# A change to a kernel

A Trainium2 kernel in raw Bass. Each change is traced through the code before it is run; then its result is given, and at the end why.

## The inputs

From the reference program:

~~~python
kernel_name = 'mk_decoder_preln_d1_seqx_r2_1687d3'
~~~

The reference program's inputs, by name, type and shape:

~~~text
x: float32 [16, 100, 512]
ctx_768: float32 [16, 722, 384]
L0_attn_Wq: float32 [512, 512]
L0_attn_bq: float32 [512]
L0_attn_Wk: float32 [512, 512]
L0_attn_bk: float32 [512]
L0_attn_Wv: float32 [512, 512]
L0_attn_bv: float32 [512]
L0_attn_Wo: float32 [512, 512]
L0_attn_bo: float32 [512]
L0_xattn_q_w: float32 [512, 512]
L0_xattn_q_b: float32 [512]
L0_xattn_kv_w: float32 [384, 1024]
L0_xattn_kv_b: float32 [1024]
L0_xattn_proj_w: float32 [512, 512]
L0_xattn_proj_b: float32 [512]
L0_ffn_gate_w: float32 [8, 512]
L0_ffn_gate_b: float32 [8]
L0_ffn_expert_w: float32 [8, 512, 512]
L0_ffn_expert_b: float32 [8, 512]
~~~

## The kernel

This version passes the check below. Parts that the changes do not touch are left out, as marked.

~~~python
from contextlib import ExitStack
import concourse.bass as bass
import numpy as np
from concourse import mybir
F32 = mybir.dt.float32
F16 = mybir.dt.float16
ALU = mybir.AluOpType
ACT = mybir.ActivationFunctionType
AXIS = mybir.AxisListType
P = 128
B, L, D = 16, 100, 512
LC, DC = 722, 384
H, DH = 16, 32
E = 8
T = B * L
KD, KC = D // P, DC // P
HT = P // DH
CT = 6
CW = 121
LCP = CT * CW
HC = LC // 2
HP = LCP // 2
TT = (T + P - 1) // P
TLAST = T - (TT - 1) * P
WSCALE = 32.0
PSCALE = 1.0 / (WSCALE * WSCALE)
SOFT = PSCALE / float(np.sqrt(DH))
EPS = 1e-5
MASKED = -1e30
BANK = 512
# ... lines 31 to 52 stand in the diff
class Iteration:
    def __init__(self, n, odd, cross=True, prep=True, tail=True):
        self.n, self.odd, self.cross, self.prep, self.tail = n, odd, cross, prep, tail
        self.steps = [[c for c in step if (tail if c in ("TT", "TP") else prep)] for step in STEP_CHUNKS]
        self.order = [c for step in self.steps for c in step]
# ... lines 58 to 60 left out
    def _before(self, which):
        every = [c for step in STEP_CHUNKS for c in step]
        head = self._count([c for c in every if c not in ("TT", "TP")])[which]
        each = self._count(every)[which]
        if isinstance(self.n, int):
            return 0 if self.n < 0 else head if self.n == 0 else (
                2 * head + (min(self.n, B - 1) - 1) * each + (self.n - B + 1 > 0) * self._count(["TT", "TP"])[which])
        return 2 * head + (self.n - 1) * each
    def bank(self, chunk):
        every = sum(len(s) for s in STEP_CHUNKS)
        head = every - 2
        if isinstance(self.n, int):
# ... lines 73 to 76 left out
    def done(self, chunk):
        return self._before(0) + self.order.index(chunk) + 1
    def high_done(self, chunk):
        return self._before(1) + sum(c in SPLIT for c in self.order[:self.order.index(chunk) + 1])
    def all_before(self):
        return self._before(0)
def build_layer(nc, x, ctx, sWq, sbq, sWk, sbk, sWv, sbv, sWo, sbo, cWq, cbq, cWkv, cbkv, cWp, cbp,
                gW, gb, eW, eb, rope, x2_dram, out):
    with ExitStack() as stack:
        def sb(name, shape, dt=F32):
            return stack.enter_context(nc.sbuf_tensor(name, shape, dt))
        def sem(name):
            return stack.enter_context(nc.semaphore(name))
        w_self_all = sb("w_self_all", [P, 4, KD, 2, D], F16)
        w_self = {k: w_self_all[:, i] for i, k in enumerate("qkvo")}
        w_cross = {k: sb(f"w_cross_{k}", [P, KD, 2, D], F16) for k in "qp"}
        w_kv = sb("w_kv", [P, KC, 2, 2 * D], F16)
# ... lines 94 to 98 left out
        b_value = sb("b_value", [P, 2, 2, KD], F16)
# ... lines 100 to 103 left out
        s_out = x_norm
        x_mid = [sb(f"x_mid{i}", [L, D]) for i in range(2)]
        xT = sb("xT", [P, 2, KD, L], F16)
        stats = sb("stats", [P, 6])
        moments = sb("moments", [P, 2])
        shift = sb("shift", [P, 2])
# ... lines 110 to 118 stand in the diff
        s_scT = s_sc.bitcast(F16)
        s_max, s_sum, s_rinv = sb("s_max", [L, H]), sb("s_sum", [L, H]), sb("s_rinv", [L, H])
# ... lines 121 to 130 stand in the diff
        flat32 = arena[:].rearrange("p a h c -> p (a h c)").bitcast(F32)
        psum = stack.enter_context(nc.psum_tensor("psum", [P, 8, BANK], F32))
        score = [psum[:, 2 * i:2 * i + 2] for i in range(2)]
        pT = psum[:, 4:6]
        filler = [psum[:, 6], psum[:, 7]]
        const_loaded, setup_done, ident_done = sem("const_loaded"), sem("setup_done"), sem("ident_done")
        bias_ready_T, bias_done = sem("bias_ready_T"), sem("bias_done")
        raw_loaded = [sem(f"raw_loaded{i}") for i in range(5)]
        raw2_loaded = sem("raw2_loaded")
        wT_ready, wT_high, wT_low = sem("wT_ready"), sem("wT_high"), sem("wT_low")
        w_high, w_low = sem("w_high"), sem("w_low")
        x_loaded, ctx_loaded = sem("x_loaded"), sem("ctx_loaded")
        chunk_ready, chunk_high, chunk_out = sem("chunk_ready"), sem("chunk_high"), sem("chunk_out")
# ... lines 144 to 160 stand in the diff
        def wait_alone(engine, semaphore, value):
            engine.wait_ge(semaphore, value)
            if not isinstance(value, int):
                engine.sem_inc(wait_over, 1)
        def split3(pe, out_ap, pairs):
            last = None
            for i, (a, b) in enumerate(pairs):
                for j, (pa, pb) in enumerate(((0, 0), (0, 1), (1, 0))):
                    last = pe.matmul(out_ap, a(pa), b(pb), start=(i == 0 and j == 0),
                                     stop=(i == len(pairs) - 1 and j == 2))
            return last
# ... lines 172 to 181 left out
        g_raw, g_T, g_bias = x_in[0:E], sb("g_T", [P, 2, KD, E], F16), sb("g_bias", [P, E])
        k_flat = split_k[:].rearrange("p s k c -> p (s k c)").bitcast(F32)
# ... lines 184 to 190 left out
        y_zeroed, g_loaded = sem("y_zeroed"), sem("g_loaded")
        y_loaded = [sem(f"y_loaded{t}") for t in range(TT)]
        e_loaded = [sem(f"e_loaded{i}") for i in range(2)]
        f_bn, f_stats, f_half, f_rstd, f_norm = (sem(n) for n in ("f_bn", "f_stats", "f_half", "f_rstd", "f_norm"))
        f_T, f_high, f_low = sem("f_T"), sem("f_high"), sem("f_low")
        gT_ready, gT_high, gT_low = sem("gT_ready"), sem("gT_high"), sem("gT_low")
        logits_ready, route, g_exp = sem("logits_ready"), sem("route"), sem("g_exp")
        tokT_ready, tokT_out, eb_ready, eb_out = (sem(n) for n in ("tokT_ready", "tokT_out", "eb_ready", "eb_out"))
        e_T, e_high, e_low = sem("e_T"), sem("e_high"), sem("e_low")
        g_now_set, y_ready, y_done, y_stored = (sem(n) for n in ("g_now_set", "y_ready", "y_done", "y_stored"))
        rank_set = sem("rank_set")
# ... lines 202 to 213 left out
        def ffn_sync(sp):
            sp.wait_ge(chunk_out, ALL_CHUNKS)
            sp.wait_ge(x2_stored, 16 * B)
# ... lines 217 to 235 left out
        def pe_expert_T(pe, e, odd, pair, k):
# ... lines 237 to 241 left out
            for o in range(KD):
                last = pe.transpose(psum[:, 4 + k % 2, o * P:(o + 1) * P], raw_e[odd][:, o, k * P:(k + 1) * P], ident[:])
            last.then_inc(e_T, 1)
        def ffn_tensor(pe):
            pe.wait_ge(chunk_out, ALL_CHUNKS)
            pe.wait_ge(g_loaded, 32)
            for k in range(KD):
                last = pe.transpose(psum[:, 7, k * E:(k + 1) * E], g_raw[:, k * P:(k + 1) * P], ident[0:E, 0:E])
            last.then_inc(gT_ready, 1)
            pe.wait_ge(gT_low, 1)
            for t in range(TT):
# ... lines 253 to 255 left out
                for k in range(KD):
                    last = pe.transpose(psum[:, t % 4, k * P:(k + 1) * P], y_norm[t % 2][:, k * P:(k + 1) * P], ident[:])
                last.then_inc(f_T, 1)
# ... lines 259 to 264 left out
            for t in range(TT):
                if t >= 4 and t % 4 == 0:
                    pe.wait_ge(tokT_out, t // 4)
                last = pe.transpose(psum[0:E, 6, (t % 4) * P:(t % 4 + 1) * P], gates[:, t], ident[:])
                if t % 4 == 3 or t == TT - 1:
                    last.then_inc(tokT_ready, 1)
# ... lines 271 to 294 left out
        def ffn_scalar(act):
# ... lines 296 to 298 left out
            for t in range(TT):
                act.wait_ge(f_T, t + 1)
                act.activation(xT3[:, 0, :, t * P:(t + 1) * P], psum[:, t % 4].rearrange("p (k t) -> p k t", k=KD),
                               ACT.Copy).then_inc(f_high, 1)
            def expert_high(e, odd, k):
                act.wait_ge(e_T, KD * e + k + 1)
                act.activation(wT_e[odd][:, k, 0], psum[:, 4 + k % 2], ACT.Copy, scale=WSCALE).then_inc(e_high, 1)
# ... lines 306 to 308 left out
            act.activation(gates, gates, ACT.Exp).then_inc(g_exp, 1)
            for i in range((TT + 3) // 4):
                act.wait_ge(tokT_ready, i + 1)
                n = min(4, TT - 4 * i)
                act.activation(gT_tok[:, 4 * i:4 * i + n].rearrange("e t p -> e (t p)"), psum[0:E, 6, 0:n * P],
                               ACT.Copy).then_inc(tokT_out, 1)
            experts(act, lambda e, odd, pair, more: [expert_high(e + 1, 1 - odd, k) for k in range(KD)] if more else None)
        def ffn_vector(dve):
            dve.wait_ge(chunk_out, ALL_CHUNKS)
# ... lines 318 to 329 left out
            def low(t):
                dve.wait_ge(f_high, t + 1)
                dve.tensor_tensor(xT3[:, 1, :, t * P:(t + 1) * P], psum[:, t % 4].rearrange("p (k t) -> p k t", k=KD),
                                  xT3[:, 0, :, t * P:(t + 1) * P], ALU.subtract).then_inc(f_low, 1)
# ... lines 334 to 342 left out
            def expert_low(e, odd, k):
                dve.wait_ge(e_high, KD * e + k + 1)
                dve.scalar_tensor_tensor(wT_e[odd][:, k, 1], psum[:, 4 + k % 2], WSCALE, wT_e[odd][:, k, 0],
                                         ALU.mult, ALU.subtract).then_inc(e_low, 1)
            done = [0]
            def step(op):
                op.then_inc(route, 1)
                done[0] += 1
                dve.wait_ge(route, done[0])
# ... lines 352 to 382 left out
            for t in range(TT):
                dve.wait_ge(eb_ready, t + 1)
                dve.tensor_tensor(y[:, t], psum[:, 2 + t % 2, 0:D], y[:, t], ALU.add).then_inc(eb_out, 1)
            def expert(e, odd, pair, more):
                dve.wait_ge(y_done, TT * e) if not isinstance(e, int) or e > 0 else None
                dve.tensor_copy(g_now[:, odd], g_scaled[:, :, e]).then_inc(g_now_set, 1)
                dve.wait_ge(g_now_set, e + 1)
                for t in range(TT):
                    dve.wait_ge(y_ready, TT * e + t + 1)
                    dve.scalar_tensor_tensor(y[:, t], psum[:, (t + odd) % 4, 0:D], g_now[:, odd, t:t + 1], y[:, t],
                                             ALU.mult, ALU.add).then_inc(y_done, 1)
# ... lines 394 to 397 left out
        def ffn_gpsimd(pool):
            pool.wait_ge(f_stats, TT)
            pool.tensor_scalar(nmean3[:], moments3[:, :, 0], -1.0, None, ALU.mult).then_inc(f_half, 1)
            pool.tensor_scalar(rstd3[:], moments3[:, :, 1], EPS, None, ALU.add).then_inc(f_half, 1)
            pool.wait_ge(f_half, 2)
            pool.tensor_tensor(rstd3[:], rstd3[:], half[:].to_broadcast([P, TT]), ALU.pow).then_inc(f_rstd, 1)
        def pipeline(engine, body):
            peel_from = B - 3
            body(Iteration(-1, True, cross=False, tail=False))
# ... lines 407 to 410 left out
            for n in range(peel_from, B):
                body(Iteration(n, n % 2 == 1, prep=n < B - 1))
            body(Iteration(B, False, cross=False, prep=False))
# ... lines 414 to 416 left out
        def load_ctx(sp, m):
            full = CT - 1
            sp.dma_start(c_raw[:, 0:full], ctx[m, 0:full * CW].rearrange("(t p) c -> p t c", p=CW))\
              .then_inc(ctx_loaded, 16)
# ... lines 421 to 441 stand in the diff
                    wait_alone(sp, score_ready, H * n)
                wait_alone(sp, chunk_out, it.done(f"CK{2 * KD - 1}"))
# ... lines 444 to 450 stand in the diff
                wait_alone(sp, cq_split, m + 1)
# ... lines 452 to 458 stand in the diff
            for i, b in enumerate((sbq, sbk, cbq, cbkv[0:D], sbv, cbkv[D:2 * D])):
                sp.dma_start(b_rows[KD * i:KD * (i + 1)], b.rearrange("(m p) -> m p", p=P)).then_inc(const_loaded, 16)
            for dst, b in ((b_so, sbo), (b_cp, cbp)):
                sp.dma_start(dst[:], b.partition_broadcast(L)).then_inc(const_loaded, 16)
# ... lines 463 to 468 left out
            load_ctx(sp, 0)
# ... lines 470 to 480 left out
        def pe_chunk(pe, it, name):
            m = it.n + 1
            odd_m = not it.odd
            f = filler[it.bank(name)]
            done = it.done(name)
            if not (isinstance(done, int) and done <= 2):
                pe.wait_ge(chunk_out, done - 2)
            last = None
            kind, i = name[:2], int(name[2:]) if name[2:].isdigit() else 0
            if name in ("X1T", "X2T"):
                pe.wait_ge(norm_done, 2 * m + (1 if name == "X1T" else 2))
                for k in range(KD):
                    last = pe.transpose(f[:, k * L:(k + 1) * L], x_norm[:, k * P:(k + 1) * P], ident[0:L, 0:L])
            elif name in ("SQ", "SK", "CQ"):
                pe.wait_ge(chunk_out, it.done("X2T" if name == "CQ" else "X1T"))
                w = w_cross["q"] if name == "CQ" else w_self[name[1].lower()]
                for o in range(KD):
                    last = split3(pe, f[:, o * L:(o + 1) * L],
                                  [(lambda p, k=k: w[:, k, p, o * P:(o + 1) * P], lambda p, k=k: xT[:, p, k])
                                   for k in range(KD)])
            elif name == "SV":
# ... lines 502 to 531 stand in the diff
            elif name in ("OP", "TP"):
                pe.wait_ge(chunk_out, it.done("OT" if name == "OP" else "TT"))
                w = w_self["o"] if name == "OP" else w_cross["p"]
                last = split3(pe, f[0:L, 0:D], [(lambda p, k=k: oT[:, p, k], lambda p, k=k: w[:, k, p])
                                                for k in range(KD)])
            elif kind == "CX":
                pe.wait_ge(ctx_loaded, 16 * 2 * (m + 1))
                k, hf = i // 2, i % 2
                for j in range(3):
                    last = pe.transpose(f[:, j * CW:(j + 1) * CW], c_raw[:, 3 * hf + j, k * P:(k + 1) * P],
                                        ident[0:CW, 0:CW])
            elif kind == "CK":
                pe.wait_ge(chunk_out, it.done("CX5"))
                o, hf = i // 2, i % 2
                last = split3(pe, f[:, 0:HC],
                              [(lambda p, k=k: w_kv[:, k, p, o * P:(o + 1) * P],
                                lambda p, k=k: cT[:, k, p, hf * HC:(hf + 1) * HC]) for k in range(KC)])
            elif kind == "CV":
                pe.wait_ge(chunk_out, it.done("CX5"))
                last = split3(pe, f[0:CW, 0:D],
                              [(lambda p, k=k: cT[:, k, p, i * CW:(i + 1) * CW],
                                lambda p, k=k: w_kv[:, k, p, D:2 * D]) for k in range(KC)])
            last.then_inc(chunk_ready, 1)
        def pe_scores(pe, n, odd, h):
# ... lines 556 to 575 stand in the diff
            if not (isinstance(g, int) and g < 1):
                pe.wait_ge(pT_out, g)
            for t in range(CT):
                last = pe.transpose(pT[0:CW, t // 3, (t % 3) * L:(t % 3 + 1) * L],
                                    prob[h % 2][:, t * CW:(t + 1) * CW], ident[0:L, 0:L])
            last.then_inc(pT_ready, 1)
        def pe_iteration(pe, it):
            n = it.n
            begun = not (isinstance(n, int) and n <= 0)
            for h in range(H):
                if it.cross and h + 1 < H:
                    pe_scores(pe, n, it.odd, h + 1)
                elif h + 1 == H and it.prep:
# ... lines 589 to 591 left out
                if h == 0 and begun:
                    pe_head_out(pe, n - 1, not it.odd, H - 1)
                elif h > 0 and it.cross:
                    pe_head_out(pe, n, it.odd, h - 1)
                if it.cross:
                    pe_transpose_probs(pe, n, h)
        @block.tensor
        def _(pe):
# ... lines 600 to 603 left out
            for i in range(4 * KD):
# ... lines 605 to 610 left out
                for o in range(KD):
                    last = pe.transpose(psum[:, i % 8, o * P:(o + 1) * P], raw[:, w, o, k * P:(k + 1) * P], ident[:])
                last.then_inc(wT_ready, 1)
# ... lines 614 to 617 left out
            for i, w in enumerate((w_self["o"], w_cross["p"])):
                split3(pe, psum[0:L, 6 + i, 0:D],
                       [(lambda p, k=k: b_value[:, i, p, k:k + 1].to_broadcast([P, L]), lambda p, k=k: w[:, k, p])
# ... lines 621 to 624 left out
        def act_chunk(act, it, name):
            if name not in SPLIT:
                return
            f = filler[it.bank(name)]
            act.wait_ge(chunk_ready, it.done(name))
            kind, i = name[:2], int(name[2:]) if name[2:].isdigit() else 0
            if name in ("X1T", "X2T", "OT", "TT"):
# ... lines 632 to 638 stand in the diff
                op = act.activation(s_scT[:, i, 0:4 * L], f[0:L, 0:4 * L], ACT.Copy)
            elif kind == "CX":
# ... lines 641 to 651 stand in the diff
            act.activation(prob[h % 2][:, 0:LC].rearrange("q (a k) -> q a k", a=2), score[h % 2][0:L, :, 0:HC],
                           ACT.Exp, bias=c_bias[:, int(odd), h:h + 1], scale=SOFT,
                           accum_out=c_sum[:, int(odd), h:h + 1]).then_inc(exp_done, 1)
        def act_probs_high(act, n, h):
            act.wait_ge(pT_ready, H * n + h + 1)
            act.activation(probT[:, 0].rearrange("k (a c) -> k a c", a=2), pT[0:CW, :, 0:3 * L], ACT.Copy)\
               .then_inc(pT_high, 1)
        def act_iteration(act, it):
            n = it.n
            for h in range(H):
                if it.cross and h > 0:
                    act_probs_high(act, n, h - 1)
                elif h == 0 and not (isinstance(n, int) and n <= 0):
                    act_probs_high(act, n - 1, H - 1)
                for name in it.steps[h][:1]:
                    act_chunk(act, it, name)
                if it.cross and h + 1 < H:
                    act_exp(act, n, it.odd, h + 1)
                elif h + 1 == H and it.prep:
# ... lines 671 to 679 stand in the diff
            for i in range(4 * KD):
                act.wait_ge(wT_ready, i + 1)
                act.activation(w_self["qkvo"[i // KD]][:, i % KD, 0], psum[:, i % 8], ACT.Copy, scale=WSCALE)\
                   .then_inc(wT_high, 1)
            act.wait_ge(raw_loaded[4], 16)
            act.activation(w_cross["q"][:, :, 0], raw[:, 4], ACT.Copy, scale=WSCALE).then_inc(w_high, 1)
            act.wait_ge(raw2_loaded, 16 * 2)
            act.activation(w_cross["p"][:, :, 0], raw[:, 0], ACT.Copy, scale=WSCALE).then_inc(w_high, 1)
            kv = flat32[:, KD * D:KD * D + KC * 2 * D].rearrange("p (k f) -> p k f", k=KC)
            act.activation(w_kv[:, :, 0], kv, ACT.Copy, scale=WSCALE).then_inc(w_high, 1)
# ... lines 690 to 692 left out
        def dve_chunk(dve, it, name):
            n, m = it.n, it.n + 1
            odd_m = not it.odd
            f = filler[it.bank(name)]
            kind, i = name[:2], int(name[2:]) if name[2:].isdigit() else 0
            if name in SPLIT:
                dve.wait_ge(chunk_high, it.high_done(name))
            else:
                dve.wait_ge(chunk_ready, it.done(name))
            def low(dst, src, high):
                return dve.tensor_tensor(dst, src, high, ALU.subtract)
            if name in ("X1T", "X2T", "OT", "TT"):
                d = xT if name[0] == "X" else oT
                op = low(d[:, 1].rearrange("p k l -> p (k l)"), f[:, 0:KD * L], d[:, 0].rearrange("p k l -> p (k l)"))
            elif name in ("SQ", "SK"):
                if not (isinstance(n, int) and n < 0):
                    dve.wait_ge(cq_split, m) if name == "SQ" else dve.wait_ge(qk_split, 2 * m)
                op = dve.tensor_tensor((tmp_q if name == "SQ" else tmp_k)[:],
                                       f[:, 0:KD * L].rearrange("p (k l) -> p k l", k=KD),
                                       b_part[:, int(name == "SK")].unsqueeze(2).to_broadcast([P, KD, L]), ALU.add)
            elif name == "CQ":
                dve.wait_ge(qk_split, 2 * m + 1)
# ... lines 715 to 732 stand in the diff
                    dve.wait_ge(x2_stored, 16 * n)
                op = dve.scalar_tensor_tensor(x_mid[odd_m][:], f[0:L, 0:D], PSCALE, x_in[:], ALU.mult, ALU.add)
            elif name == "TP":
                buf = x_mid[not it.odd]
                dve.wait_ge(x_biased, 2 * n)
                op = dve.scalar_tensor_tensor(buf[:], f[0:L, 0:D], PSCALE, buf[:], ALU.mult, ALU.add)
            elif kind == "CX":
                c = slice((i % 2) * HP, (i % 2 + 1) * HP)
                op = low(cT[:, i // 2, 1, c], f[:, 0:HP], cT[:, i // 2, 0, c])
            elif kind == "CK":
                c = slice((i % 2) * HC, (i % 2 + 1) * HC)
# ... lines 744 to 750 stand in the diff
            dve.wait_ge(score_ready, g + 1)
            if not (isinstance(g, int) and g < 2 * H):
                dve.wait_ge(exp_done, g - H)
            dve.tensor_reduce(c_max[:, int(odd), h:h + 1], score[h % 2][0:L, :, 0:HC], AXIS.XY, ALU.max)\
               .then_inc(max_done, 1)
            dve.wait_ge(max_done, g + 1)
            dve.tensor_scalar(c_bias[:, int(odd), h:h + 1], c_max[:, int(odd), h:h + 1], -SOFT, None, ALU.mult)\
               .then_inc(bias_ready, 1)
        def dve_probs_low(dve, n, h):
# ... lines 760 to 776 stand in the diff
            dve.bn_stats(stats[0:L], src).then_inc(bn_done, 1)
            wait_alone(dve, bn_done, count + 1)
            dve.bn_aggr(moments[0:L], stats[0:L]).then_inc(stats_done, 1)
        def dve_iteration(dve, it):
            n, m = it.n, it.n + 1
            begun = not (isinstance(n, int) and n <= 0)
            for h in range(H):
                if it.cross and h + 1 < H:
                    dve_max(dve, n, it.odd, h + 1)
# ... lines 786 to 818 stand in the diff
                if h == H - 1 and it.prep and not (isinstance(n, int) and n == B - 2):
                    dve.wait_ge(x_loaded, 16 * (n + 3))
                    dve_stats(dve, x_in[:], 2 * m + 2)
        @block.vector
        def _(dve):
# ... lines 824 to 826 left out
            dve.memset(c_raw[96:CW, CT - 1], 0.0).then_inc(setup_done, 1)
            for i in range(2):
                last = dve.memset(prob[i][:, LC:LCP], 0.0)
            last.then_inc(setup_done, 1)
# ... lines 831 to 834 left out
            dve.tensor_scalar(b_part[:].rearrange("p b k -> p (b k)"), psum[:, 7, 0:6 * KD], WSCALE, None, ALU.mult)\
# ... lines 836 to 839 left out
            dve.tensor_tensor(b_value[:, :, 1], b_part[:, 4:6], b_value[:, :, 0], ALU.subtract).then_inc(bv_split, 1)
            dve.wait_ge(x_loaded, 16)
            dve_stats(dve, x_in[:], 0)
            for i in range(4 * KD):
                dve.wait_ge(wT_high, i + 1)
                w = w_self["qkvo"[i // KD]]
                dve.scalar_tensor_tensor(w[:, i % KD, 1], psum[:, i % 8], WSCALE, w[:, i % KD, 0],
                                         ALU.mult, ALU.subtract).then_inc(wT_low, 1)
            kv = flat32[:, KD * D:KD * D + KC * 2 * D].rearrange("p (k f) -> p k f", k=KC)
            for i, (w, src) in enumerate(((w_cross["q"], raw[:, 4]), (w_cross["p"], raw[:, 0]), (w_kv, kv))):
                dve.wait_ge(w_high, i + 1)
                dve.scalar_tensor_tensor(w[:, :, 1], src, WSCALE, w[:, :, 0], ALU.mult, ALU.subtract)\
                   .then_inc(w_low, 1)
            dve.wait_ge(setup_done, 5)
            for i, b in enumerate((b_so, b_cp)):
                dve.wait_ge(bv_ready, i + 1)
                dve.scalar_tensor_tensor(b[:], psum[0:L, 6 + i, 0:D], PSCALE, b[:], ALU.mult, ALU.add)\
# ... lines 857 to 859 left out
        def pool_norm(pool, src, count, x_bias):
            wait_alone(pool, stats_done, count + 1)
            pool.tensor_scalar(shift[0:L, 0:1], moments[0:L, 0:1], -1.0, None, ALU.mult).then_inc(ln_shift, 1)
            pool.tensor_scalar(shift[0:L, 1:2], moments[0:L, 1:2], EPS, None, ALU.add).then_inc(ln_shift, 1)
# ... lines 864 to 866 left out
            pool.tensor_scalar(x_norm[:], src, shift[0:L, 0:1], rstd[0:L, 0:1], ALU.add, ALU.mult)\
                .then_inc(norm_done, 1)
            pool.wait_ge(norm_done, count + 1)
            pool.tensor_tensor(src, src, x_bias[:], ALU.add).then_inc(x_biased, 1)
        def pool_split_q(pool, count):
            pool.tensor_copy(split_qk[:, QHIGH], tmp_q[:]).then_inc(cq_high, 1)
            pool.wait_ge(cq_high, count + 1)
            return pool.tensor_tensor(split_qk[:, QLOW], tmp_q[:], split_qk[:, QHIGH], ALU.subtract)
        def pool_iteration(pool, it):
            n, m = it.n, it.n + 1
            begun = not (isinstance(n, int) and n <= 0)
            if it.prep:
                for i, name in enumerate(("SQ", "SK")):
                    tmp = (tmp_q, tmp_k)[i]
                    pool.wait_ge(chunk_out, it.done(name))
# ... lines 882 to 889 stand in the diff
                    else:
                        pool.tensor_copy(split_qk[:, KHIGH], tmp_k[:]).then_inc(qk_high, 1)
# ... lines 892 to 908 stand in the diff
        @block.gpsimd
        def _(pool):
            pool.wait_ge(ident_done, 1)
            pool.affine_select(out=ident[:], in_=ident[:], compare_op=ALU.not_equal, fill=1.0, base=0,
# ... lines 913 to 924 left out
def rotation_table():
    i = np.arange(DH // 2, dtype=np.float32)
    theta = np.arange(L, dtype=np.float32)[None, :] * np.power(np.float32(10000.0), -2.0 * i / DH,
                                                               dtype=np.float32)[:, None]
    both = (np.cos(theta) + np.sin(theta)).astype(np.float32)
    return np.ascontiguousarray(np.tile(both, (2 * HT, 1)))
def kernel(**inputs):
# ... lines 932 to 935 left out
    for name in _INS:
        a = np.ascontiguousarray(inputs[name])
        arrays[f"in_{name}"] = a
        args.append(nc.dram_tensor(f"in_{name}", a.shape, mybir.dt.from_np(a.dtype), kind="ExternalInput").ap())
    arrays["in_rotation"] = rotation_table()
    args.append(nc.dram_tensor("in_rotation", (P, L), F32, kind="ExternalInput").ap())
    args.append(nc.dram_tensor("x2_scratch", (B, L, D), F32, kind="Internal").ap())
    args.append(nc.dram_tensor("out_0", (B, L, D), F32, kind="ExternalOutput").ap())
    build_layer(nc, *args)
    return run_bass_kernel_spmd(nc, [arrays], core_ids=[0]).results[0]["out_0"]
~~~

## The check

Each version is built for the chip and then run in the instruction-level simulator with its race detector on. The run must end, and the outputs must be finite and agree with the reference within bounds. A version can fail by a data race, a semaphore race, a deadlock, NaN or inf, wrong values, a read of memory that it has not written, or a refusal by the build. The simulator fills memory that was never written with NaN and refuses most reads of bytes that still belong to an earlier tile.

## Change 1, to the kernel above

~~~diff
--- before.py
+++ after.py
@@ -31,22 +31,22 @@
 OCOL = 304
 KLOW, KHIGH, QLOW, QHIGH = range(4)
 STEP_CHUNKS = [
-    ["X1T", "CX0"],
-    ["SQ", "SK", "CX1"],
-    ["SV", "CX2", "CX3"],
-    ["TT", "CX4", "CX5"],
-    ["SS0", "SS1", "TP"],
-    ["SS2", "SS3", "CK0"],
-    ["CK1", "CK2"],
-    ["SP0", "SP1", "CK3"],
-    ["SP2", "SP3", "CK4"],
-    ["SO", "CK5", "CK6"],
-    ["OT", "CK7"],
-    ["OP", "CV0", "CV1"],
-    ["CV2", "X2T", "CV3"],
-    ["CQ", "CV4"],
+    ["X1T", "CX0", "CX1"],
+    ["SQ", "SK", "CX2"],
+    ["SV", "CX3", "CX4"],
+    ["CX5", "SS0", "SS1"],
+    ["SS2", "SS3", "TT"],
+    ["TP", "CK0"],
+    ["SP0", "SP1", "CK1"],
+    ["SP2", "SP3", "CK2"],
+    ["SO0", "SO1", "CK3"],
+    ["OT", "CK4", "CK5"],
+    ["OP", "CK6"],
+    ["CK7", "CV0"],
+    ["X2T", "CV1"],
+    ["CQ", "CV2"],
+    ["CV3", "CV4"],
     ["CV5"],
-    [],
 ]
 SPLIT = ("X1T", "SV", "SP0", "SP1", "SP2", "SP3", "OT", "X2T", "TT") + tuple(
     [f"CX{c}" for c in range(6)] + [f"CK{c}" for c in range(8)] + [f"CV{c}" for c in range(6)])
@@ -110,9 +110,8 @@
         rstd = sb("rstd", [P, 1])
         tmp_q, tmp_k = sb("tmp_q", [P, KD, L]), sb("tmp_k", [P, KD, L])
         split_qk = sb("split_qk", [P, 4, KD, L], F16)
-        stack_qk = sb("stack_qk", [3 * DH, 2, H, L], F16)
         stack_q = [sb(f"stack_q{i}", [3 * DH, H, L], F16) for i in range(2)]
-        sv = sb("sv", [L, 2, D], F16)
+        sv = sb("sv", [L, H, 2, DH], F16)
         c_raw = sb("c_raw", [CW, CT, DC])
         c_flat = c_raw[:].rearrange("p t c -> p (t c)")
         s_sc = c_flat[0:L, 0:H * L].rearrange("q (g c) -> q g c", g=4)
@@ -121,10 +120,11 @@
         oT = xT
         cT = sb("cT", [P, KC, 2, LCP], F16)
         split_k = sb("split_k", [P, 2, KD, LC], F16)
-        cv = [sb(f"cv{i}", [CW, 2, CT, D], F16) for i in range(2)]
+        cv = [sb(f"cv{i}", [CW, CT, H, 2, DH], F16) for i in range(2)]
         prob = [sb(f"prob{i}", [L, LCP]) for i in range(2)]
         probT = sb("probT", [CW, 2, CT * L], F16)
-        c_max, c_bias, c_sum, c_rinv = (sb(n, [L, 2, H]) for n in ("c_max", "c_bias", "c_sum", "c_rinv"))
+        c_max, c_bias, c_sum = (sb(n, [L, 2, H]) for n in ("c_max", "c_bias", "c_sum"))
+        c_rinv = sb("c_rinv", [L, H])
         c_out = sb("c_out", [L, D])
         arena = sb("arena", [P, 2, H, LC], F16)
         stack_k = [arena[0:3 * DH, i] for i in range(2)]
@@ -144,17 +144,17 @@
         bn_done, stats_done, ln_shift, ln_rstd, norm_done = (
             sem(n) for n in ("bn_done", "stats_done", "ln_shift", "ln_rstd", "norm_done"))
         x_biased = sem("x_biased")
-        qk_rotated, qk_high, qk_split, qk_stacked = (
-            sem(n) for n in ("qk_rotated", "qk_high", "qk_split", "qk_stacked"))
-        cq_high, cq_split, cq_stacked = sem("cq_high"), sem("cq_split"), sem("cq_stacked")
-        s_max_done, s_shifted, s_exp, s_sum_done, s_rinv_done = (
-            sem(n) for n in ("s_max_done", "s_shifted", "s_exp", "s_sum_done", "s_rinv_done"))
-        k_stacked = sem("k_stacked")
+        qk_rotated, qk_high, qk_split = (sem(n) for n in ("qk_rotated", "qk_high", "qk_split"))
+        cq_high, cq_split = sem("cq_high"), sem("cq_split")
+        s_max_done, s_shifted, s_exp, s_sum_done, s_rinv_done, s_out_done = (
+            sem(n) for n in ("s_max_done", "s_shifted", "s_exp", "s_sum_done", "s_rinv_done", "s_out_done"))
+        cq_stacked = [sem(f"cq_stacked{c}") for c in range(HT)]
+        k_stacked = [sem(f"k_stacked{c}") for c in range(HT)]
         score_ready, max_done, bias_ready, exp_done = (
             sem(n) for n in ("score_ready", "max_done", "bias_ready", "exp_done"))
         pT_ready, pT_high, pT_low, pT_out, head_done = (
             sem(n) for n in ("pT_ready", "pT_high", "pT_low", "pT_out", "head_done"))
-        c_rinv_done, c_out_done = sem("c_rinv_done"), sem("c_out_done")
+        c_rinv_done, c_summed, c_out_done = sem("c_rinv_done"), sem("c_summed"), sem("c_out_done")
         bv_high, bv_split, bv_ready, bv_folded = (sem(n) for n in ("bv_high", "bv_split", "bv_ready", "bv_folded"))
         x2_stored = sem("x2_stored")
         wait_over = sem("wait_over")
@@ -421,21 +421,12 @@
             sp.dma_start(c_raw[0:LC - full * CW, full], ctx[m, full * CW:LC]).then_inc(ctx_loaded, 16)
         def sync_iteration(sp, it):
             n, m = it.n, it.n + 1
-            if it.prep:
-                wait_alone(sp, qk_split, 2 * m + 2)
-                if not (isinstance(n, int) and n < 0):
-                    wait_alone(sp, chunk_out, it.all_before())
-                for j in range(HT):
-                    for r, slots in enumerate(((KHIGH, QHIGH), (KHIGH, QLOW), (KLOW, QHIGH))):
-                        for i, slot in enumerate(slots):
-                            sp.dma_start(stack_qk[DH * r:DH * (r + 1), i, j::HT],
-                                         split_qk[DH * j:DH * (j + 1), slot]).then_inc(qk_stacked, 16)
-            if it.prep and not (isinstance(n, int) and n == B - 2):
-                wait_alone(sp, chunk_out, it.done("SO"))
-                load_ctx(sp, n + 2)
             if it.tail:
                 wait_alone(sp, chunk_out, it.done("TP"))
                 sp.dma_start(x2_dram[n - 1], x_mid[1 if not it.odd else 0][:]).then_inc(x2_stored, 16)
+            if it.prep and not (isinstance(n, int) and n == B - 2):
+                wait_alone(sp, chunk_out, it.done("SO1"))
+                load_ctx(sp, n + 2)
             if it.prep:
                 odd_m = not it.odd
                 if it.tail:
@@ -444,7 +435,7 @@
                 for c in range(HT):
                     for r, part in enumerate((0, 0, 1)):
                         sp.dma_start(stack_k[odd_m][DH * r:DH * (r + 1), c::HT],
-                                     split_k[DH * c:DH * (c + 1), part]).then_inc(k_stacked, 16)
+                                     split_k[DH * c:DH * (c + 1), part]).then_inc(k_stacked[c], 16)
                 if not (isinstance(n, int) and n == B - 2):
                     wait_alone(sp, chunk_out, it.done("OP"))
                     load_x(sp, n + 2)
@@ -452,7 +443,7 @@
                 for c in range(HT):
                     for r, slot in enumerate((QHIGH, QLOW, QHIGH)):
                         sp.dma_start(stack_q[odd_m][DH * r:DH * (r + 1), c::HT],
-                                     split_qk[DH * c:DH * (c + 1), slot]).then_inc(cq_stacked, 16)
+                                     split_qk[DH * c:DH * (c + 1), slot]).then_inc(cq_stacked[c], 16)
         @block.sync
         def _(sp):
             sp.dma_start(rope_t[:], rope).then_inc(const_loaded, 16)
@@ -502,30 +493,29 @@
                 last = split3(pe, f[0:L, 0:D], [(lambda p, k=k: xT[:, p, k], lambda p, k=k: w_self["v"][:, k, p])
                                                 for k in range(KD)])
             elif kind == "SS":
-                pe.wait_ge(qk_stacked, 16 * 6 * HT * (m + 1))
-                for j in range(4):
-                    h = 4 * i + j
-                    last = pe.matmul(f[0:L, j * L:(j + 1) * L], stack_qk[:, 1, h], stack_qk[:, 0, h],
-                                     start=True, stop=True)
+                pe.wait_ge(qk_split, 2 * m + 2)
+                rows = slice(DH * i, DH * (i + 1))
+                for o in range(KD):
+                    for c, (a, b) in enumerate(((QHIGH, KHIGH), (QHIGH, KLOW), (QLOW, KHIGH))):
+                        last = pe.matmul(f[0:L, o * L:(o + 1) * L], split_qk[rows, a, o], split_qk[rows, b, o],
+                                         start=c == 0, stop=c == 2)
             elif kind == "SP":
-                pe.wait_ge(s_exp, m + 1)
+                pe.wait_ge(s_exp, 2 * m + i // 2 + 1)
                 for j in range(4):
                     last = pe.transpose(f[0:L, j * L:(j + 1) * L], s_sc[:, i, j * L:(j + 1) * L], ident[0:L, 0:L])
-            elif name == "SO":
+            elif kind == "SO":
                 pe.wait_ge(chunk_out, it.done("SP3"))
-                for h in range(H):
-                    def probs(p, h=h):
-                        c = (p * 4 + h % 4) * L
-                        return s_scT[:, h // 4, c:c + L]
-                    last = split3(pe, f[0:L, h * DH:(h + 1) * DH],
-                                  [(probs, lambda p, h=h: sv[:, p, h * DH:(h + 1) * DH])])
+                for j in range(H // 2):
+                    h = H // 2 * i + j
+                    for p in range(2):
+                        c = (p * 4 + h // 4) * L
+                        last = pe.matmul(f[0:L, j * 2 * DH:(j + 1) * 2 * DH], s_scT[:, h % 4, c:c + L],
+                                         sv[:, h].rearrange("k p d -> k (p d)"), start=p == 0, stop=p == 1)
             elif name in ("OT", "TT"):
                 if name == "OT":
-                    pe.wait_ge(chunk_out, it.done("SO"))
-                elif it.cross:
-                    pe.wait_ge(pT_out, H * it.n + 1)
+                    pe.wait_ge(s_out_done, 2 * m + 2)
                 else:
-                    pe.wait_ge(c_out_done, 1)
+                    pe.wait_ge(c_out_done, it.n)
                 src = s_out if name == "OT" else c_out
                 for k in range(KD):
                     last = pe.transpose(f[:, k * L:(k + 1) * L], src[:, k * P:(k + 1) * P], ident[0:L, 0:L])
@@ -556,20 +546,22 @@
             g = H * n + h
             if not (isinstance(g, int) and g < 2):
                 pe.wait_ge(exp_done, g - 1)
-            if h == 0:
-                pe.wait_ge(k_stacked, 16 * 3 * HT * (n + 1))
-                pe.wait_ge(cq_stacked, 16 * 3 * HT * (n + 1))
+            if h < HT:
+                pe.wait_ge(k_stacked[h], 16 * 3 * (n + 1))
+                pe.wait_ge(cq_stacked[h], 16 * 3 * (n + 1))
             for hf in range(2):
                 last = pe.matmul(score[h % 2][0:L, hf, 0:HC], stack_q[odd][:, h],
                                  stack_k[odd][:, h, hf * HC:(hf + 1) * HC], start=True, stop=True)
             last.then_inc(score_ready, 1)
         def pe_head_out(pe, n, odd, h):
             pe.wait_ge(pT_out, H * n + h + 1)
-            o = OCOL + DH * (h % 4)
-            split3(pe, pT[0:L, 0, o:o + DH],
-                   [(lambda p, t=t: probT[:, p, t * L:(t + 1) * L],
-                     lambda p, t=t: cv[odd][:, p, t, h * DH:(h + 1) * DH]) for t in range(CT)])\
-                .then_inc(head_done, 1)
+            o = OCOL + 2 * DH * (h % 2)
+            for t in range(CT):
+                for p in range(2):
+                    last = pe.matmul(pT[0:L, h % 4 // 2, o:o + 2 * DH], probT[:, p, t * L:(t + 1) * L],
+                                     cv[odd][:, t, h].rearrange("k p d -> k (p d)"),
+                                     start=t + p == 0, stop=t + p == CT)
+            last.then_inc(head_done, 1)
         def pe_transpose_probs(pe, n, h):
             g = H * n + h
             pe.wait_ge(exp_done, g + 1)
@@ -632,7 +624,7 @@
                 dst = (xT if name[0] == "X" else oT)[:, 0].rearrange("p k l -> p (k l)")
                 op = act.activation(dst, f[:, 0:KD * L], ACT.Copy)
             elif name == "SV":
-                op = act.activation(sv[:, 0], f[0:L, 0:D], ACT.Copy)
+                op = act.activation(sv[:, :, 0], f[0:L, 0:D].rearrange("k (h d) -> k h d", h=H), ACT.Copy)
             elif kind == "SP":
                 if i == 0:
                     act.wait_ge(s_sum_done, it.n + 2)
@@ -641,11 +633,12 @@
                 op = act.activation(cT[:, i // 2, 0, (i % 2) * HP:(i % 2 + 1) * HP], f[:, 0:HP], ACT.Copy)
             elif kind == "CK":
                 if i == 0 and not (isinstance(it.n, int) and it.n < 0):
-                    act.wait_ge(k_stacked, 16 * 3 * HT * (it.n + 1))
+                    for c in range(HT):
+                        act.wait_ge(k_stacked[c], 16 * 3 * (it.n + 1))
                 op = act.activation(split_k[:, 0, i // 2, (i % 2) * HC:(i % 2 + 1) * HC], f[:, 0:HC],
                                     ACT.Identity, bias=b_part[:, 3, i // 2:i // 2 + 1])
             elif kind == "CV":
-                op = act.activation(cv[not it.odd][:, 0, i], f[0:CW, 0:D], ACT.Copy)
+                op = act.activation(cv[not it.odd][:, i, :, 0], f[0:CW, 0:D].rearrange("k (h d) -> k h d", h=H), ACT.Copy)
             op.then_inc(chunk_high, 1)
         def act_exp(act, n, odd, h):
             act.wait_ge(bias_ready, H * n + h + 1)
@@ -671,9 +664,11 @@
                     act_exp(act, n + 1, not it.odd, 0)
                 for name in it.steps[h][1:]:
                     act_chunk(act, it, name)
-                if h == 6 and it.prep:
-                    act.wait_ge(s_shifted, n + 2)
-                    act.activation(s_sc[:, :, :], s_sc[:, :, :], ACT.Exp, scale=SOFT).then_inc(s_exp, 1)
+                if h in (4, 5) and it.prep:
+                    i = h - 4
+                    act.wait_ge(s_shifted, 4 * (n + 1) + 2 * i + 2)
+                    act.activation(s_sc[:, 2 * i:2 * i + 2], s_sc[:, 2 * i:2 * i + 2], ACT.Exp, scale=SOFT)\
+                       .then_inc(s_exp, 1)
         @block.scalar
         def _(act):
             raw = flat32[:, 0:5 * KD * D].rearrange("p (w k f) -> p w k f", w=5, k=KD)
@@ -715,18 +710,17 @@
                 op = dve.tensor_tensor(tmp_q[:], f[:, 0:KD * L].rearrange("p (k l) -> p k l", k=KD),
                                        b_part[:, 2].unsqueeze(2).to_broadcast([P, KD, L]), ALU.add)
             elif name == "SV":
-                op = low(sv[:, 1], f[0:L, 0:D], sv[:, 0])
+                op = low(sv[:, :, 1], f[0:L, 0:D].rearrange("k (h d) -> k h d", h=H), sv[:, :, 0])
             elif kind == "SS":
                 op = dve.tensor_tensor(s_sc[:, i].rearrange("q (j k) -> q j k", j=4),
                                        f[0:L, 0:4 * L].rearrange("q (j k) -> q j k", j=4),
                                        mask[:].unsqueeze(1).to_broadcast([L, 4, L]), ALU.add)
             elif kind == "SP":
                 op = low(s_scT[:, i, 4 * L:8 * L], f[0:L, 0:4 * L], s_scT[:, i, 0:4 * L])
-            elif name == "SO":
-                dve.wait_ge(s_rinv_done, m + 1)
-                op = dve.tensor_tensor(s_out[:].rearrange("q (h d) -> q h d", h=H),
-                                       f[0:L, 0:D].rearrange("q (h d) -> q h d", h=H),
-                                       s_rinv[:].unsqueeze(2).to_broadcast([L, H, DH]), ALU.mult)
+            elif kind == "SO":
+                parts = f[0:L].rearrange("q (h p d) -> q h p d", p=2, d=DH)
+                op = dve.tensor_reduce(s_out[:, i * D // 2:(i + 1) * D // 2].rearrange("q (h d) -> q h d", h=H // 2),
+                                       parts.rearrange("q h p d -> q h d p"), AXIS.X, ALU.add)
             elif name == "OP":
                 dve.wait_ge(x_biased, 2 * m + 1)
                 if not (isinstance(n, int) and n < 1):
@@ -744,7 +738,7 @@
                 op = dve.scalar_tensor_tensor(split_k[:, 1, i // 2, c], f[:, 0:HC], b_part[:, 3, i // 2:i // 2 + 1],
                                               split_k[:, 0, i // 2, c], ALU.add, ALU.subtract)
             elif kind == "CV":
-                op = low(cv[odd_m][:, 1, i], f[0:CW, 0:D], cv[odd_m][:, 0, i])
+                op = low(cv[odd_m][:, i, :, 1], f[0:CW, 0:D].rearrange("k (h d) -> k h d", h=H), cv[odd_m][:, i, :, 0])
             op.then_inc(chunk_out, 1)
         def dve_max(dve, n, odd, h):
             g = H * n + h
@@ -760,17 +754,17 @@
             dve.wait_ge(pT_high, H * n + h + 1)
             return dve.tensor_tensor(probT[:, 1].rearrange("k (a c) -> k a c", a=2), pT[0:CW, :, 0:3 * L],
                                      probT[:, 0].rearrange("k (a c) -> k a c", a=2), ALU.subtract)
-        def dve_inverse(dve, n, odd, group):
-            dve.wait_ge(exp_done, H * n + 4 * group + 4)
-            s = slice(4 * group, 4 * group + 4)
-            dve.reciprocal(c_rinv[:, int(odd), s], c_sum[:, int(odd), s]).then_inc(c_rinv_done, 1)
-        def dve_heads_out(dve, n, odd, group):
-            dve.wait_ge(c_rinv_done, 4 * n + group + 1)
+        def dve_inverse(dve, n, odd):
+            dve.wait_ge(exp_done, H * n + H)
+            if not (isinstance(n, int) and n < 1):
+                dve.wait_ge(c_out_done, n)
+            dve.reciprocal(c_rinv[:], c_sum[:, int(odd)]).then_inc(c_rinv_done, 1)
+        def dve_heads_sum(dve, n, group):
             dve.wait_ge(head_done, H * n + 4 * group + 4)
-            s = slice(4 * group, 4 * group + 4)
-            return dve.tensor_tensor(c_out[:, 4 * DH * group:4 * DH * (group + 1)].rearrange("q (h d) -> q h d", h=4),
-                                     pT[0:L, 0, OCOL:OCOL + 4 * DH].rearrange("q (h d) -> q h d", h=4),
-                                     c_rinv[:, int(odd), s].unsqueeze(2).to_broadcast([L, 4, DH]), ALU.mult)
+            parts = pT[0:L, :, OCOL:OCOL + 4 * DH].rearrange("q a (b p d) -> q a b p d", p=2, d=DH)
+            return dve.tensor_reduce(
+                c_out[:, 4 * DH * group:4 * DH * (group + 1)].rearrange("q (a b d) -> q a b d", a=2, b=2),
+                parts.rearrange("q a b p d -> q a b d p"), AXIS.X, ALU.add)
         def dve_stats(dve, src, count):
             if not (isinstance(count, int) and count < 1):
                 dve.wait_ge(ln_shift, 2 * count)
@@ -786,33 +780,33 @@
                 elif h + 1 == H and it.prep:
                     dve_max(dve, n + 1, not it.odd, 0)
                 if h == 0 and begun:
-                    dve_inverse(dve, n - 1, not it.odd, 3)
+                    dve_inverse(dve, n - 1, not it.odd)
                     dve_probs_low(dve, n - 1, H - 1).then_inc(pT_out, 1)
                     if not it.cross:
-                        dve_heads_out(dve, n - 1, not it.odd, 3).then_inc(c_out_done, 1)
+                        dve_heads_sum(dve, n - 1, 3).then_inc(c_summed, 1)
                 elif h > 0 and it.cross:
                     if (h - 1) % 4 == 0 and (h > 1 or begun):
-                        if h > 1:
-                            dve_inverse(dve, n, it.odd, (h - 1) // 4 - 1)
                         dve_probs_low(dve, n, h - 1).then_inc(pT_low, 1)
-                        if h > 1:
-                            dve_heads_out(dve, n, it.odd, (h - 1) // 4 - 1).then_inc(pT_out, 1)
+                        if h == 1:
+                            dve_heads_sum(dve, n - 1, 3).then_inc(pT_out, 1)
                         else:
-                            dve_heads_out(dve, n - 1, not it.odd, 3).then_inc(pT_out, 1)
+                            dve_heads_sum(dve, n, (h - 1) // 4 - 1).then_inc(pT_out, 1)
                     else:
                         dve_probs_low(dve, n, h - 1).then_inc(pT_out, 1)
                 if h == 7 and it.prep:
-                    dve.wait_ge(s_exp, m + 1)
+                    dve.wait_ge(s_exp, 2 * m + 2)
                     dve.tensor_reduce(s_sum[:], s_sc.rearrange("q g (j k) -> q (g j) k", j=4), AXIS.X, ALU.add)\
                        .then_inc(s_sum_done, 1)
                     dve.wait_ge(s_sum_done, m + 1)
-                    dve.reciprocal(s_rinv[:], s_sum[:]).then_inc(s_rinv_done, 1)
+                    dve.reciprocal(s_rinv[:].rearrange("q (o g) -> q g o", g=HT),
+                                   s_sum[:].rearrange("q (g o) -> q g o", g=HT)).then_inc(s_rinv_done, 1)
                 for name in it.steps[h]:
                     dve_chunk(dve, it, name)
-                    if name == "SS3":
-                        dve.wait_ge(chunk_out, it.done("SS3"))
-                        dve.tensor_reduce(s_max[:], s_sc.rearrange("q g (j k) -> q (g j) k", j=4), AXIS.X, ALU.max)\
-                           .then_inc(s_max_done, 1)
+                    if name[:2] == "SS":
+                        i = int(name[2])
+                        dve.wait_ge(chunk_out, it.done(name))
+                        dve.tensor_reduce(s_max[:, 4 * i:4 * i + 4], s_sc[:, i].rearrange("q (j k) -> q j k", j=4),
+                                          AXIS.X, ALU.max).then_inc(s_max_done, 1)
                     if name == "OP":
                         dve.wait_ge(chunk_out, it.done("OP"))
                         dve_stats(dve, x_mid[not it.odd][:], 2 * m + 1)
@@ -882,8 +876,8 @@
                     pool.tensor_tensor(tmp[:], tmp[:], rope_t[:].unsqueeze(1).to_broadcast([P, KD, L]), ALU.mult)\
                         .then_inc(qk_rotated, 1)
                     if i == 0 and not (isinstance(n, int) and n < 0):
-                        pool.wait_ge(qk_stacked, 16 * 6 * HT * m)
-                        pool.wait_ge(cq_stacked, 16 * 3 * HT * m)
+                        for c in range(HT):
+                            pool.wait_ge(cq_stacked[c], 16 * 3 * m)
                     wait_alone(pool, qk_rotated, 2 * m + i + 1)
                     if i == 0:
                         pool_split_q(pool, 2 * m).then_inc(qk_split, 1)
@@ -892,17 +886,26 @@
                         pool.wait_ge(qk_high, m + 1)
                         pool.tensor_tensor(split_qk[:, KLOW], tmp_k[:], split_qk[:, KHIGH], ALU.subtract)\
                             .then_inc(qk_split, 1)
+            if begun:
+                pool.wait_ge(c_rinv_done, n)
+                pool.wait_ge(pT_out, H * n + 1) if it.cross else pool.wait_ge(c_summed, 1)
+                heads = c_out[:].rearrange("q (h d) -> q h d", h=H)
+                pool.tensor_tensor(heads, heads, c_rinv[:].unsqueeze(2).to_broadcast([L, H, DH]), ALU.mult)\
+                    .then_inc(c_out_done, 1)
             if it.prep:
-                pool.wait_ge(s_max_done, m + 1)
-                for g in range(2):
-                    last = pool.tensor_tensor(s_sc[:, 2 * g:2 * g + 2].rearrange("q g (j k) -> q (g j) k", j=4),
-                                              s_sc[:, 2 * g:2 * g + 2].rearrange("q g (j k) -> q (g j) k", j=4),
-                                              s_max[:, 8 * g:8 * g + 8].unsqueeze(2).to_broadcast([L, 8, L]),
-                                              ALU.subtract)
-                last.then_inc(s_shifted, 1)
+                for g in range(4):
+                    pool.wait_ge(s_max_done, 4 * m + g + 1)
+                    scores = s_sc[:, g].rearrange("q (j k) -> q j k", j=4)
+                    pool.tensor_tensor(scores, scores, s_max[:, 4 * g:4 * g + 4].unsqueeze(2).to_broadcast([L, 4, L]),
+                                       ALU.subtract).then_inc(s_shifted, 1)
+                for i in range(2):
+                    pool.wait_ge(s_rinv_done, m + 1)
+                    pool.wait_ge(chunk_out, it.done(f"SO{i}"))
+                    heads = s_out[:, i * D // 2:(i + 1) * D // 2].rearrange("q (h d) -> q h d", h=H // 2)
+                    pool.tensor_tensor(heads, heads, s_rinv[:, i * H // 2:(i + 1) * H // 2].unsqueeze(2)
+                                       .to_broadcast([L, H // 2, DH]), ALU.mult).then_inc(s_out_done, 1)
                 pool_norm(pool, x_mid[not it.odd][:], 2 * m + 1, b_cp)
-                pool.wait_ge(chunk_out, it.done("CQ"))
-                wait_alone(pool, qk_stacked, 16 * 6 * HT * (m + 1))
+                wait_alone(pool, chunk_out, it.done("CQ"))
                 pool_split_q(pool, 2 * m + 1).then_inc(cq_split, 1)
                 if not (isinstance(n, int) and n == B - 2):
                     pool_norm(pool, x_in[:], 2 * m + 2, b_so)
~~~

### Trace

1. Hunks, in order.
   - STEP_CHUNKS is regrouped: 40 chunks (39 before), SO becomes SO0/SO1, and the SS, SP, TT, TP, CK and CV chunks move.
   - Buffers: `stack_qk` goes; `sv` and `cv` become [.., H, 2, DH]; `c_rinv` becomes [L, H].
   - Semaphores: `qk_stacked` goes; `cq_stacked` and `k_stacked` become lists of HT; `s_out_done` and `c_summed` are new.
   - SP queue: the stack_qk DMAs go, `load_ctx` moves after the TP store and waits for SO1, and stacking increments per c.
   - PE: SS reads `split_qk` by 32-row groups; SP waits `s_exp` at half granularity; SO and head_out write 64-column groups; TT waits `c_out_done`.
   - ACT: SV and CV layouts; the exponential is split in two, at h = 4 and 5.
   - DVE: SO and heads become reductions; one inverse per iteration; a maximum per SS chunk.
   - Pool: normalises c_out and s_out; shifts per group; the qk_stacked waits go.

2. Step indices, counted from the new list: 0 X1T, 1 SQ, 2 SV, 3 CX5/SS0/SS1, 4 SS2/SS3/TT, 5 TP/CK0, 6 SP0/SP1/CK1, 7 SP2/SP3/CK2, 8 SO0/SO1/CK3, 9 OT, 10 OP, 11 CK7/CV0, 12 X2T, 13 CQ, 14 CV3/CV4, 15 CV5. That is 16 lists for H = 16. The lines inside `bank` that turn 40 into a parity are left out, so nothing is drawn from them.

3. Removed qk_stacked waits: what now guards `split_qk`? SS reads it directly after `pe.wait_ge(qk_split, 2 * m + 2)`. The CQ split overwrites the Q slots after `wait_alone(pool, chunk_out, it.done("CQ"))`, and CQ follows all SS chunks in the chunk order, so those reads are over. The next SQ split waits every `cq_stacked[c]` at 48·m, a full DMA count for each queue of copies.

4. Head mapping. SS chunk i, column o holds head 4·o+i. SO uses `s_scT[:, h % 4, c:c + L]` with `c = (p * 4 + h // 4) * L`. Head 6 gives group 2, column 1, which matches. The rearranged reciprocal writes s_rinv in head order from s_sum in (g, o) order. Consistent.

5. pe_head_out: for h = 3 the bank index is 1 and columns 368 to 431, clear of the transposes' 0 to 299. `stop=t + p == CT` is met only at t=5, p=1, and start only at t=0, p=0. DVE's group sum reads both banks after `head_done`, and PE does not write pT again until `pT_out`, which that sum increments. No bank conflict arises there.

6. c_out: Pool waits `pT_out` at H·n+1, on the group-3 sum, and `c_rinv_done` at n. DVE writes group 0 of the next set at h = 5, after its own TT chunk at step 4, which waited for `chunk_high`; PE has read c_out by then. This closes.

7. Self-attention softmax in the first trip, n = -1, m = 0, with TT and TP dropped. DVE at h = 3 does CX5, SS0, SS1, each SS followed by a maximum (`s_max_done` 1, 2). At h = 4, SS2 and SS3 bring it to 4. Pool shifts each group, so `s_shifted` reaches 4. ACT at h = 4 waits `4 * (n + 1) + 2 * i + 2` = 2, and at h = 5 it waits 4; `s_exp` becomes 1, then 2. All these can be met.

8. Now h = 6. PE: SP0 waits `s_exp` at 2·0+0+1 = 1, satisfied; it transposes and increments `chunk_ready`. Who consumes it? ACT's `it.steps[6][:1]` is SP0, and act_chunk has `if i == 0:` `act.wait_ge(s_sum_done, it.n + 2)`, which is 1. That wait protects s_sc, because the ACT write goes to `s_scT[:, i, 0:4 * L]`, the same bytes.

9. Who increments `s_sum_done`? Only DVE, in the block `if h == 7 and it.prep:`, with the reduction `.then_inc(s_sum_done, 1)`. The block stands before `for name in it.steps[h]` of the same h. In the old list SP0 stood at index 7 (0 X1T, 1 SQ, 2 SV, 3 TT, 4 SS0, 5 SS2, 6 CK1, 7 SP0), so the sum was issued just ahead of the SP0 chunk. In the new list SP0 is at 6, and the condition still says 7.

10. Is DVE able to get from h = 6 to h = 7 without ACT's SP0? At h = 6 DVE runs `dve_chunk` for SP0. SP0 is in SPLIT, so it executes `dve.wait_ge(chunk_high, it.high_done(name))`. The count for n = -1 up to SP0 is X1T, CX0 to CX5, SV, CK0, SP0 = 10. ACT has produced 9 before SP0, and the tenth is attached to the SP0 activation itself, which waits for `s_sum_done` of 1.

11. The cycle: DVE waits for `chunk_high` 10; ACT cannot give it until `s_sum_done` is 1; DVE gives that only at h = 7, later in its own stream. Can another engine supply either? The printed increments of `chunk_high` are all in act_chunk, and those of `s_sum_done` are only the one reduction. Could ACT or DVE pass the wait by reordering? The Trainium skill's TensorE page states that ACT and DVE queues are strict FIFO; only PE pulls weight loads ahead. The waits stand in program order on each stream, so neither is passed.

12. Does something fail earlier? The setup is hardly touched. Before h = 6 of n = -1 only X1T, CX, SQ, SK, SV, SS and CK0 run. The SS matmuls use 32-row operands starting at partitions 0, 32, 64 and 96, which are valid row-tile starts on TensorE; successive SS chunks use alternating filler banks, and `chunk_out` at done-2 gates reuse. The new `s_max` slice, `sv` strides and reductions are SBUF or single PSUM input operands on DVE. In heads_sum the input has four free dimensions, and the output three, within the operand's 4-D layout. Space shrinks by 6,400 bytes per partition with stack_qk gone.

13. Remaining: SP's `load_ctx` waits SO1 after TP; SO1 (step 8) follows TP (step 5) and CK7 (step 11) comes later, so the order alone makes no cycle. `s_out_done` 2·m+2 for OT is reached after SO0 and SO1 with `s_rinv_done`.

14. Forecast: the s_sum block left at h = 7 while SP0 moved to step 6 blocks ACT and DVE on each other in the very first iteration, on every schedule. No race or value fault is found ahead of it. The run should stop with a deadlock.

Verdict before the run: it deadlocks (chance of passing: 3 in 100).

### Result

The version deadlocked.

~~~text
DeadlockException: Deadlock detected!
simulate(): machine quiescent with 29 timeline(s) still parked — deadlock:
  core 0 I-11332: parked on SemWait { wait: SyncWait { sync_type: semaphore, id: 136, ant_name: Some("s_rinv_done"), wait_mode: sem_ge_imm, wait_value: Some(1), wait_reg: None }, receive_overhead_ns: 8 }
  core 0 I-77: parked on SemWait { wait: SyncWait { sync_type: semaphore, id: 120, ant_name: Some("chunk_out"), wait_mode: sem_ge_imm, wait_value: Some(23), wait_reg: None }, receive_overhead_ns: 0 }
  core 0 I-7881: parked on SemWait { wait: SyncWait { sync_type: semaphore, id: 135, ant_name: Some("s_sum_done"), wait_mode: sem_ge_imm, wait_value: Some(1), wait_reg: None }, receive_overhead_ns: 8 }
[cut]
~~~

## Trying a fix

Steps 8 to 11 found it: `s_sum_done` at 1 is ACT's wait for SP0. `s_rinv_done` at 1 is Pool's, and `chunk_out` at 23 is SP's wait for SO1, both downstream. The message is cut. The sum must run at h = 6, ahead of SP0.

~~~diff
--- before.py
+++ after.py
@@ -794,5 +794,5 @@
                     else:
                         dve_probs_low(dve, n, h - 1).then_inc(pT_out, 1)
-                if h == 7 and it.prep:
+                if h == 6 and it.prep:
                     dve.wait_ge(s_exp, 2 * m + 2)
                     dve.tensor_reduce(s_sum[:], s_sc.rearrange("q g (j k) -> q (g j) k", j=4), AXIS.X, ALU.add)\
~~~

At h = 6 DVE sums before its SP0 wait. ACT issues the second exponential at h = 5, so `s_exp` reaches 2·m+2 without SP0. ACT's SP0 overwrite still waits for the sum, and no count changes. The risk is a fault hidden by the early stop: filler banks with 40 chunks rest on left-out lines of `bank`, and `c_out`, the head sums and the 32-row SS matmuls have not run through yet. A pass is likelier than not. Chance of passing: 78 in 100.

The patched version passed the check.

The run confirms that moving the sum to h = 6 clears the deadlock; it was not run on a chip. The patch cures the fault and keeps the change. Moving SP0 and SP1 back to index 7 would also put the sum ahead of DVE's SP0 wait; that was not run. The forecast's "the 32-row SS matmuls have not run through yet" is false: SS0 to SS3 of n = -1 were over.

## Why change 1 failed

The deciding rule is in the code: each side's wait needs an increment that stands behind the other's wait in an in-order stream. In the starting kernel the sum block and SP0 both stood at index 7, with the sum first, so the increment always went out ahead of DVE's own wait. A chip would hang too; not run.

The trace in hindsight. Steps 8 to 11 decided it. Recounted, these hold, as do 40 chunks against 39 and the 6,400 bytes of stack_qk.

The patched version keeps the head mapping, the pT sums, the c_out ordering and the later `load_ctx`, so the doubts closed in steps 3 to 6 and 13 caused no failure in the check.

Step 12's "successive SS chunks use alternating filler banks" rests on left-out lines of `bank`, the very lines step 2 set aside. No second fault was named, and none showed.

Step 5's "PE does not write pT again until `pT_out`, which that sum increments" is false. In `pe_iteration` at h = 4 the transposes of head 4 follow the output of head 3 and, of `pT_out`, need only that of head 3, so they write pT before the sum of group 0. The step's conclusion stands for two reasons together: DVE issues the sum after `dve_probs_low` of head 4, which waits for `pT_high`, and ACT gives that only after `pT_ready`, when those transposes are over; and PE's next write to pT, the output of head 4, does wait for the `pT_out` which that sum increments.

To carry over. When a step table is regrouped, look up every hard-coded condition on `h` against the new index of the chunk that waits on its result. Check that the producer on one in-order engine stands before that engine's own wait for the chunk.
